# A change to a kernel

A Trainium2 kernel in Tile for eight cores. Each change is traced through the code before it is run; then its result is given, and at the end why.

## The inputs

From the reference program:

~~~python
kernel_name = 'mk_seq_postln_d2_jaxref_r4_33772b'
~~~

The reference program's inputs, by name, type and shape, before any split over the cores:

~~~text
L0_attn_x: bfloat16 [4, 1024, 256]
L0_attn_W_in: bfloat16 [1024, 256]
L0_attn_conv_w: bfloat16 [512, 1, 4]
L0_attn_conv_b: bfloat16 [512]
L0_attn_W_x: bfloat16 [96, 512]
L0_attn_W_dt: bfloat16 [512, 64]
L0_attn_b_dt: bfloat16 [512]
L0_attn_A_log: bfloat16 [512, 16]
L0_attn_W_out: bfloat16 [256, 512]
L0_ffn_w1: bfloat16 [1024, 256]
L0_ffn_b1: bfloat16 [1024]
L0_ffn_w2: bfloat16 [256, 1024]
L0_ffn_b2: bfloat16 [256]
L1_attn_Wq: bfloat16 [256, 256]
L1_attn_Wk: bfloat16 [256, 256]
L1_attn_Wv: bfloat16 [256, 256]
L1_attn_Wo: bfloat16 [256, 256]
L1_attn_bo: bfloat16 [256]
L1_ffn_router_W: bfloat16 [256, 15]
L1_ffn_router_b: bfloat16 [15]
L1_ffn_sW1: bfloat16 [256, 256]
L1_ffn_sb1: bfloat16 [256]
L1_ffn_sW2: bfloat16 [256, 256]
L1_ffn_sb2: bfloat16 [256]
L1_ffn_eW1: bfloat16 [15, 256, 256]
L1_ffn_eb1: bfloat16 [15, 256]
L1_ffn_eW2: bfloat16 [15, 256, 256]
L1_ffn_eb2: bfloat16 [15, 256]
~~~

## The kernel

This version passes the check below.

~~~python
import numpy as np
import ml_dtypes
import concourse.bass as bass
import concourse.tile as tile
from concourse import mybir
from concourse.libnrt import PhysicalAddress, get_dma_mask_from_physical, logical_to_physical_core_id
f32 = mybir.dt.float32
bf = mybir.dt.bfloat16
A = mybir.ActivationFunctionType
ALU = mybir.AluOpType
AX = mybir.AxisListType
f16 = mybir.dt.float16
NEG = -1.0e30
EPS = 1e-5
DVE_C = ()
SAFE = 75.0
FILL = 1900
FILL_T = 1400
TW = 2560
def input_shard_spec():
    return {
        "L0_attn_x": (("core_a", "core_b"), None, None),
        "L0_attn_W_dt": ("hbm", None),
        "L0_attn_b_dt": ("hbm",),
        "L0_attn_A_log": ("hbm", None),
    }
def _tables():
    a = np.arange(128)[:, None]
    b = np.arange(128)[None, :]
    t = np.zeros((2, 128, 20, 128), np.float32)
    for p in range(2):
        tri = np.where(a <= b, 0.0, NEG)
        band = np.where((a <= b) & (a >= b - 64), 0.0, NEG)
        prev = np.where(a >= b + 64, 0.0, NEG)
        for v in range(2):
            t[p, :, v] = tri
            t[p, :, 2 + v] = 0.0 if p == 1 else NEG
            t[p, :, 4 + v] = band
            t[p, :, 6 + v] = prev
            t[p, :, 8 + v] = band
            t[p, :, 10 + v] = prev if p == 1 else NEG
        t[p, :, 12] = tri.T
        t[p, :, 13] = band.T
        t[p, :, 14] = 0.0 if p == 1 else NEG
        t[p, :, 15] = prev.T
        t[p, :, 16] = prev.T if p == 1 else NEG
        t[p, :, 17] = 1.0
        h = np.arange(128) // 16
        t[p, :, 18, 0] = np.where(h % 2 == 0, 0.25, 0.0)
        t[p, :, 18, 1] = np.where(h % 2 == 1, 0.25, 0.0)
        for i in range(8):
            t[p, :, 18, 8 + i] = h == i
    oh = np.zeros((16, 16, 128), np.float32)
    for e in range(16):
        oh[e, e, :] = 1.0
    bft = ml_dtypes.bfloat16
    return np.eye(128, dtype=np.float32).astype(bft), t.astype(bft), oh.astype(bft)
def kernel(tc, ins, outs):
    nc = tc.nc
    idn, tabs, onehot = _tables()
    id_d = nc.inline_tensor(idn, "idn")
    tab_d = nc.inline_tensor(tabs, "tabs")
    oh_d = nc.inline_tensor(onehot, "onehot")
    out = outs[0]
    x_in = ins["L0_attn_x"]
    bc_d = nc.dram_tensor("bc_scratch", [32, 1024], f16)
    from contextlib import ExitStack
    with ExitStack() as st:
        st.enter_context(nc.allow_low_precision("16-bit operands, fp32 accumulation"))
        cst = st.enter_context(tc.sbuf_pool(name="cst", bufs=1))
        wk = st.enter_context(tc.sbuf_pool(name="wk", bufs=2))
        nat = st.enter_context(tc.sbuf_pool(name="nat", bufs=1))
        pp = st.enter_context(tc.psum_pool(name="pp", bufs=1))
        mam = st.enter_context(tc.sbuf_pool(name="mam", bufs=1))
        fst = ExitStack()
        fr = fst.enter_context(tc.sbuf_pool(name="fr", bufs=1))
        PB = {"mm": 3, "yacc": 1, "acc": 2, "S": 2}
        def ptile(tag, shape=(128, 512), dt=f32):
            return pp.tile(list(shape), dt, name=tag, tag=tag, bufs=PB[tag])
        def act_copy(o, i):
            nc.scalar.activation(o, i, A.Copy)
        def dve_copy(o, i):
            nc.vector.tensor_copy(o, i)
        ET = mybir.EngineType
        cols = [0.0]
        def mm_(o_, lhsT, rhs, **kw):
            n_ = 1
            for d_ in rhs.shape[1:]:
                n_ *= d_
            cols[0] += n_ * rhs.shape[0] / 128.0
            nc.tensor.matmul(o_, lhsT=lhsT, rhs=rhs, **kw)
        zt = cst.tile([128, 512], bf, name="zt")
        nc.vector.memset(zt[:], 0.0)
        def filler(o_, n, start):
            for i in range(n):
                mm_(o_, lhsT=zt[:, 0:128], rhs=zt[:], start=start, stop=start)
        def fill_to(o_, target, start=False):
            while cols[0] < target:
                filler(o_, 1, start)
            cols[0] = 0.0
        st.enter_context(tc.manual_schedule(engines={ET.PE, ET.Activation, ET.DVE, ET.Pool, ET.SP}))
        identt = cst.tile([128, 128], bf, name="identt")
        ident = identt[:]
        identh = cst.tile([128, 128], f16, name="identh")
        win = fr.tile([128, 6, 256], bf, name="win")
        W_in = ins["L0_attn_W_in"]
        xn = fr.tile([128, 8, 256], bf, name="xn")
        cw = cst.tile([128, 4, 4], bf, name="cw")
        cb = cst.tile([128, 4], bf, name="cb")
        wx = fr.tile([96, 512], bf, name="wx")
        alog = cst.tile([128, 2, 16], bf, name="alog")
        wdt = fr.tile([128, 2, 64], bf, name="wdt")
        bdt = cst.tile([128, 2], bf, name="bdt")
        wout = nat.tile([128, 2, 512], bf, name="wout")
        xown = cst.tile([128, 4, 256], bf, name="xown")
        tab = cst.tile([128, 20, 128], bf, name="tab")
        w1n = nat.tile([128, 8, 256], bf, name="w1n")
        w2n = nat.tile([128, 2, 1024], bf, name="w2n")
        qkvo_n = nat.tile([128, 4, 2, 256], bf, name="qkvo_n")
        rows = cst.tile([1, 1024 + 256 * 4 + 16], bf, name="rows")
        eb1 = cst.tile([16, 256], bf, name="eb1")
        rw = cst.tile([128, 2, 15], bf, name="rw")
        oh = cst.tile([16, 16, 128], bf, name="oh")
        eb2 = cst.tile([15, 256], bf, name="eb2")
        ew = {}
        def x_load(eng, a, n):
            eng.dma_start(out=xn[:, a:a + n, :], in_=x_in[0, a * 128:(a + n) * 128, :].rearrange("(b p) h -> p b h", p=128))
        nc.scalar.dma_start(out=ident, in_=id_d[:, :])
        nc.sync.dma_start(out=win[:, 0:4, :], in_=W_in[0:512, :].rearrange("(t p) h -> p t h", p=128))
        x_load(nc.scalar, 0, 2)
        nc.sync.dma_start(out=cw[:], in_=ins["L0_attn_conv_w"].rearrange("(t p) o k -> p t (o k)", p=128))
        nc.scalar.dma_start(out=cb[:], in_=ins["L0_attn_conv_b"].rearrange("(t p) -> p t", p=128))
        nc.sync.dma_start(out=wx[:], in_=ins["L0_attn_W_x"][:, :])
        nc.scalar.dma_start(out=alog[:], in_=ins["L0_attn_A_log"].rearrange("(t p) n -> p t n", p=128))
        nc.sync.dma_start(out=wdt[:], in_=ins["L0_attn_W_dt"].rearrange("(t p) r -> p t r", p=128))
        nc.scalar.dma_start(out=bdt[:], in_=ins["L0_attn_b_dt"].rearrange("(t p) -> p t", p=128))
        x_load(nc.sync, 2, 6)
        nc.sync.dma_start(out=w1n[:], in_=ins["L0_ffn_w1"].rearrange("(t p) d -> p t d", p=128))
        nc.sync.dma_start(out=w2n[:], in_=ins["L0_ffn_w2"].rearrange("(t p) d -> p t d", p=128))
        par_s = nc.sync.partition_id() % 2
        par_v = nc.vector.partition_id() % 2
        nc.sync.dma_start(out=win[:, 4:6, :], in_=W_in[bass.ds(par_s * 256 + 512, 256), :].rearrange("(t p) h -> p t h", p=128))
        woi = ins["L0_attn_W_out"].rearrange("(t p) d -> p t d", p=128)
        ro = {}
        def loads_a():
            for s_, off in ((0, par_s * 256), (1, (1 - par_s) * 256)):
                nc.sync.dma_start(out=wout[:, :, s_ * 256:(s_ + 1) * 256], in_=woi[:, :, bass.ds(off, 256)])
            for i, nm in enumerate(("Wq", "Wk", "Wv", "Wo")):
                nc.sync.dma_start(out=qkvo_n[:, i], in_=ins["L1_attn_" + nm].rearrange("(t p) d -> p t d", p=128))
            nc.sync.dma_start(out=xown[:], in_=x_in[0, :, :].rearrange("(j two p) h -> two p j h", p=128, two=2)[bass.ds(par_s, 1), :, :, :].rearrange("o p j h -> p (o j) h"))
            nc.sync.dma_start(out=tab[:], in_=tab_d[bass.ds(par_s, 1), :, :, :].rearrange("o p a b -> p (o a) b"))
            pos = 0
            for nm, src, n in (("b1", ins["L0_ffn_b1"], 1024), ("b2", ins["L0_ffn_b2"], 256), ("bo", ins["L1_attn_bo"], 256),
                               ("sb2", ins["L1_ffn_sb2"], 256), ("rb", ins["L1_ffn_router_b"], 15)):
                nc.sync.dma_start(out=rows[0:1, pos:pos + n], in_=src.rearrange("(o n) -> o n", o=1))
                ro[nm] = rows[0:1, pos:pos + n]
                pos += n if n != 15 else 16
        def loads_b():
            nc.sync.dma_start(out=rw[:], in_=ins["L1_ffn_router_W"].rearrange("(t p) e -> p t e", p=128))
            nc.sync.dma_start(out=oh[:], in_=oh_d[:, :, :])
            nc.sync.dma_start(out=eb1[0:15, :], in_=ins["L1_ffn_eb1"][:, :])
            nc.sync.dma_start(out=eb1[15:16, :], in_=ins["L1_ffn_sb1"].rearrange("(o n) -> o n", o=1))
            nc.sync.dma_start(out=eb2[:], in_=ins["L1_ffn_eb2"][:, :])
        def loads_c():
            fst.close()
            late = st.enter_context(tc.sbuf_pool(name="late", bufs=1, reuse_waits="tile"))
            ew[1] = late.tile([128, 16, 2, 256], bf, name="ew1")
            ew[2] = late.tile([128, 16, 2, 256], bf, name="ew2")
            for dst, a_, b_ in ((ew[1], "eW1", "sW1"), (ew[2], "eW2", "sW2")):
                nc.sync.dma_start(out=dst[:, 0:15].rearrange("p e t h -> p (e t) h"), in_=ins["L1_ffn_" + a_].rearrange("e (t p) h -> p (e t) h", p=128))
                nc.sync.dma_start(out=dst[:, 15], in_=ins["L1_ffn_" + b_].rearrange("(t p) h -> p t h", p=128))
        ones_row = tab[0:1, 17, :]
        def transpose_to(dst, srcs, width=128, eng=dve_copy, parts=128, tag="mm"):
            dt = srcs[0].dtype
            ps = ptile(tag, (128, len(srcs), 128), dt)
            idt = ident if dt == bf else identh[:]
            for i, s in enumerate(srcs):
                w = s.shape[0]
                nc.tensor.transpose(ps[0:s.shape[1], i, 0:w], s, idt[0:w, 0:w])
            def fin(e=None):
                (e or eng)(dst, ps[0:parts, :, 0:width])
            if eng is None:
                return fin
            fin()
        half = cst.tile([128, 1], f32, name="half")
        xT = fr.tile([128, 2, 8, 128], bf, name="xT")
        winT = fr.tile([128, 2, 6, 128], bf, name="winT")
        wxT = fr.tile([128, 4, 96], bf, name="wxT")
        wdtT = fr.tile([64, 2, 128], bf, name="wdtT")
        cdiag = fr.tile([128, 4, 4, 128], bf, name="cdiag")
        cwf = cst.tile([128, 4, 4], f32, name="cwf")
        cbf = cst.tile([128, 4], f32, name="cbf")
        bdtf = cst.tile([128, 2], f32, name="bdtf")
        Aneg = cst.tile([128, 2, 16], f32, name="Aneg")
        xs = fr.tile([128, 4, 1028], f16, name="xs")
        xc = fr.tile([128, 4, 1024], f16, name="xc")
        res = cst.tile([128, 2, 1024], f16, name="res")
        xd = fr.tile([96, 1024], f16, name="xd")
        delta = cst.tile([128, 2, 1024], f32, name="delta")
        du = cst.tile([128, 2, 1024], f16, name="du")
        xTf = xT[:].rearrange("p k b l -> p k (b l)")
        def xs_mm(t, a, n, eng):
            ps = ptile("mm", (128, n))
            for k in range(2):
                mm_(ps[:], lhsT=winT[:, k, t, :], rhs=xTf[:, k, a:a + n], start=k == 0, stop=k == 1)
            eng(xs[:, t, 3 + a:3 + a + n], ps[:])
        def conv_mm(t, a, n, tag="mm"):
            ps = ptile(tag, (128, n))
            for k in range(4):
                mm_(ps[:], lhsT=cdiag[:, t, k, :], rhs=xs[:, t, a + k:a + k + n], start=k == 0, stop=k == 3)
            nc.scalar.activation(xc[:, t, a:a + n], ps[:], A.Silu, bias=cbf[:, t:t + 1])
        def xdbl_mm(a, n):
            ps = ptile("acc", (128, n))
            for t in range(4):
                mm_(ps[0:96, :], lhsT=wxT[:, t, :], rhs=xc[:, t, a:a + n], start=t == 0, stop=t == 3)
            nc.vector.tensor_copy(xd[:, a:a + n], ps[0:96, :])
            nc.sync.dma_start(out=bc_d[:, a:a + n], in_=xd[64:96, a:a + n])
        def delta_mm(t, a, n):
            ps = ptile("mm", (128, n))
            mm_(ps[:], lhsT=wdtT[:, t, :], rhs=xd[0:64, a:a + n], start=True, stop=True)
            nc.scalar.activation(delta[:, t, a:a + n], ps[:], A.Softplus, bias=bdtf[:, t:t + 1])
        def du_mul(t, a, n):
            nc.vector.tensor_tensor(du[:, t, a:a + n], delta[:, t, a:a + n], xc[:, bass.ds(par_v * 2 + t, 1), a:a + n].rearrange("p o l -> p (o l)"), ALU.mult)
        def res_mm(t, a, n):
            ps = ptile("mm", (128, n))
            for k in range(2):
                mm_(ps[:], lhsT=winT[:, k, 4 + t, :], rhs=xTf[:, k, a:a + n], start=k == 0, stop=k == 1)
            nc.scalar.activation(res[:, t, a:a + n], ps[:], A.Silu)
        fp = ptile("yacc")
        filler(fp[:], 9, True)
        nc.gpsimd.memset(half[:], -0.5)
        for t in range(4):
            nc.gpsimd.memset(xs[:, t, 0:3], 0.0)
        nc.scalar.activation(Aneg[:], alog[:], A.Exp)
        al = cst.tile([128, 10], f32, name="al")
        w1s = w1n[:].rearrange("p t d -> p (t d)").bitcast(f16).rearrange("p (t d) -> p t d", t=8)
        w2s = w2n[:].rearrange("p t d -> p (t d)").bitcast(f16).rearrange("p (t d) -> p t d", t=2)
        warm = cst.tile([128, 1], f32, name="warm")
        nc.scalar.activation(warm[:], half[:], A.Silu)
        nc.gpsimd.tensor_copy(cwf[:], cw[:])
        nc.gpsimd.tensor_copy(cbf[:], cb[:])
        nc.gpsimd.tensor_copy(bdtf[:], bdt[:])
        nc.gpsimd.tensor_scalar(Aneg[:], Aneg[:], -1.0, None, ALU.mult)
        transpose_to(winT[:, 0, 0:4], [win[:, t, 0:128] for t in range(4)], eng=act_copy)
        transpose_to(winT[:, 1, 0:4], [win[:, t, 128:256] for t in range(4)], eng=act_copy)
        transpose_to(xT[:, :, 0:2, :], [xn[:, b, k * 128:(k + 1) * 128] for k in range(2) for b in range(2)], eng=None)(
            lambda o, i: nc.vector.tensor_copy(o, i.rearrange("p (k b) l -> p k b l", k=2)))
        for t in range(4):
            for k in range(4):
                nc.vector.tensor_scalar(cdiag[:, t, k, :], ident, cwf[:, t, k:k + 1], None, ALU.mult)
            xs_mm(t, 0, 256, act_copy if t % 2 else dve_copy)
        filler(fp[:], 2, True)
        for t in range(4):
            conv_mm(t, 0, 256, tag="mm")
        transpose_to(wxT[:], [wx[:, t * 128:(t + 1) * 128] for t in range(4)], width=96, tag="S")
        transpose_to(wdtT[:], [wdt[:, t, :] for t in range(2)], parts=64, tag="S")
        nc.vector.tensor_copy(identh[:], ident)
        filler(fp[:], 3, True)
        nc.vector.tensor_reduce(al[:, 0:8], w1n[:], AX.X, ALU.add, apply_absolute_value=True)
        nc.vector.tensor_scalar(al[:, 0:8], al[:, 0:8], 1.0 / 256, None, ALU.mult)
        xdbl_mm(0, 256)
        nc.vector.tensor_reduce(al[:, 8:10], w2n[:], AX.X, ALU.add, apply_absolute_value=True)
        nc.vector.tensor_scalar(al[:, 8:10], al[:, 8:10], 1.0 / 1024, None, ALU.mult)
        nc.gpsimd.tensor_scalar(w1n[:], w1n[:], 3.0e38, 1.0, ALU.mult, ALU.min)
        for t in range(8):
            nc.gpsimd.tensor_scalar(w1s[:, t], w1n[:, t], -1.0, al[:, t:t + 1], ALU.max, ALU.mult)
        nc.gpsimd.tensor_scalar(w2n[:], w2n[:], 3.0e38, 1.0, ALU.mult, ALU.min)
        for t in range(2):
            nc.gpsimd.tensor_scalar(w2s[:, t], w2n[:, t], -1.0, al[:, 8 + t:9 + t], ALU.max, ALU.mult)
        filler(fp[:], 3, True)
        for t in range(2):
            delta_mm(t, 0, 256)
        filler(fp[:], 5, True)
        for t in range(2):
            du_mul(t, 0, 256)
        KVW = 256 + 272 + 2
        ysend = cst.tile([128, 4, 256], bf, name="ysend")
        yrecv = cst.tile([128, 4, 256], bf, name="yrecv")
        ykeep = cst.tile([128, 4, 256], bf, name="ykeep")
        kvown = cst.tile([128, 4, KVW], f16, name="kvown")
        kvrecv = cst.tile([128, 5, KVW], f16, name="kvrecv")
        osend = cst.tile([128, 4, 256], bf, name="osend")
        okown = cst.tile([128, 2], f32, name="okown")
        okall = cst.tile([128, 8, 2], f32, name="okall")
        oall = nc.dram_tensor("oall", [4, 8, 128, 256], bf)
        oall2 = nc.dram_tensor("oall2", [4, 8, 128, 256], bf)
        nc.gpsimd.memset(kvrecv[:, 0, :], 0.0)
        coll = st.enter_context(tc.collective(replica_groups=[list(range(8))], shared_outs=[yrecv[:], kvrecv[:, 1:5], okall[:], oall[:, :, :, :], oall2[:, :, :, :]], sems=17))
        sems = list(coll.sems)
        def pair_send(dst, src, sem):
            for arm in tc.SwitchCoreId([mybir.EngineType.Pool], n=128):
                r = arm.logical % 8
                phys = logical_to_physical_core_id(arm.logical - r + (r ^ 1), arm.node_id_4, trn_type="TRN2")
                pa = PhysicalAddress.from_phys(phys)
                coll.remote_dma(dst, src, remote_sem=sem, dma_engine_mask=get_dma_mask_from_physical(arm.pa.phys, phys), pid=pa.pnc, routing_id=pa.rid)
            coll.wait_inc(sem, 16, acquire=[dst], expected_ns=2500)
        hst = cst.tile([128, 2, 16], f32, name="hst")
        free = dict(PB)
        def acq(tag):
            while free[tag] == 0:
                yield
            free[tag] -= 1
        def rel(tag):
            free[tag] += 1
        def ln_a(src):
            stt = wk.tile([128, 6], f32, name="ln_st", tag="ln_st", bufs=4)
            mv = wk.tile([128, 2], f32, name="ln_mv", tag="ln_mv", bufs=4)
            rs = wk.tile([128, 1], f32, name="ln_rs", tag="ln_rs", bufs=4)
            nc.vector.bn_stats(stt[:], src)
            nc.vector.bn_aggr(mv[:], stt[:])
            nc.vector.tensor_scalar(rs[:], mv[:, 1:2], EPS, None, ALU.add)
            nc.gpsimd.tensor_tensor(rs[:], rs[:], half[:], ALU.pow)
            return mv, rs
        def ln_b(dst, src, mr):
            nc.vector.tensor_scalar(dst, src, mr[0][:, 0:1], mr[1][:], ALU.subtract, ALU.mult)
        def to_T(dst, src):
            return transpose_to(dst, [src[:, k * 128:(k + 1) * 128] for k in range(2)], eng=None)
        LC = 256
        NS = 64
        bcg, yacc, dpt, dat, hct = {}, {}, {}, {}, {}
        def mamba_load(c):
            c0 = c * LC
            for g in range(4):
                b_ = mam.tile([128, 4, LC], f16, name="brep", tag="brep", bufs=6)
                c_ = mam.tile([128, 4, LC], f16, name="crep", tag="crep", bufs=6)
                nc.sync.dma_start(out=b_[:], in_=bc_d[4 * g:4 * g + 4, c0:c0 + LC].unsqueeze(0).broadcast_to((128, 4, LC)))
                nc.sync.dma_start(out=c_[:], in_=bc_d[16 + 4 * g:20 + 4 * g, c0:c0 + LC].unsqueeze(0).broadcast_to((128, 4, LC)))
                bcg[c, g] = (b_, c_)
        def m_dbu(p):
            c, pr = divmod(p, 8)
            brep = bcg[c, pr // 2][0]
            dbt = wk.tile([128, 2, 2, LC], f16, name="dbt", tag="dbt", bufs=3)
            n0 = (pr % 2) * 2
            (nc.gpsimd if pr % 4 == 3 else nc.vector).tensor_tensor(
                dbt[:], du[:, :, c * LC:(c + 1) * LC].unsqueeze(1).broadcast_to((128, 2, 2, LC)),
                brep[:, n0:n0 + 2, :].unsqueeze(2).broadcast_to((128, 2, 2, LC)), ALU.mult)
            dpt[p] = dbt
        def m_exp(s):
            c, n = divmod(s, 16)
            da = wk.tile([128, 2, LC], f16, name="da", tag="da", bufs=10)
            for t in range(2):
                nc.scalar.activation(da[:, t], delta[:, t, c * LC:(c + 1) * LC], A.Exp, scale=Aneg[:, t, n:n + 1])
            dat[s] = da
        def m_main(s):
            c, n = divmod(s, 16)
            h = wk.tile([128, 2, LC], bf, name="h", tag="h", bufs=3)
            da, dps = dat.pop(s), dpt[s // 2][:, s % 2]
            for t in range(2):
                init = 0.0 if c == 0 else hst[:, t, n:n + 1]
                nc.vector.tensor_tensor_scan(h[:, t], da[:, t], dps[:, t], init, ALU.mult, ALU.add)
            if c < 3:
                nc.gpsimd.tensor_copy(hst[:, :, n], h[:, :, LC - 1])
            hc = wk.tile([128, 2, LC], bf, name="hc", tag="hc", bufs=4)
            nc.gpsimd.tensor_tensor(hc[:], h[:], bcg[c, n // 4][1][:, n % 4].unsqueeze(1).broadcast_to((128, 2, LC)), ALU.mult)
            hct[s] = hc
        def m_y(s):
            c, n = divmod(s, 16)
            if n == 0:
                yacc[c] = ptile("yacc", (128, 2, LC))
            mm_(yacc[c][:].rearrange("p t l -> p (t l)"), lhsT=ident, rhs=hct.pop(s)[:].rearrange("p t l -> p (t l)"), start=n == 0, stop=n == 15)
        def m_out(c):
            yv = yacc[c][:].rearrange("p t (two l) -> p t two l", two=2)
            rv = res[:, :, c * LC:(c + 1) * LC].rearrange("p t (two l) -> p t two l", two=2)
            for dst, sel in ((ysend, 1 - par_v), (ykeep, par_v)):
                nc.vector.tensor_tensor(dst[:, c, :].rearrange("p (t l) -> p t l", t=2), yv[:, :, bass.ds(sel, 1)].rearrange("p t o l -> p t (o l)"),
                                        rv[:, :, bass.ds(sel, 1)].rearrange("p t o l -> p t (o l)"), ALU.mult)
        woutT = cst.tile([128, 4, 256], bf, name="woutT")
        w1T = cst.tile([128, 2, 8, 128], f16, name="w1T")
        w2T = cst.tile([128, 8, 256], f16, name="w2T")
        qkvoT = cst.tile([128, 4, 2, 256], bf, name="qkvoT")
        qmask = cst.tile([128, 2], f32, name="qmask")
        expctl = {"hold": False}
        def gen_pro():
            transpose_to(xT[:, 0, 2:8, :], [xn[:, b, 0:128] for b in range(2, 8)])
            yield
            transpose_to(xT[:, 1, 2:8, :], [xn[:, b, 128:256] for b in range(2, 8)])
            yield
            for t in range(4):
                xs_mm(t, 256, 384, act_copy)
                if t % 2:
                    yield
            for t in range(4):
                xs_mm(t, 640, 384, dve_copy if t % 2 else act_copy)
                if t % 2:
                    yield
            for k in range(2):
                transpose_to(winT[:, k, 4:6], [win[:, 4 + t, k * 128:(k + 1) * 128] for t in range(2)])
            expctl["hold"] = True
            yield
            for t in range(4):
                conv_mm(t, 256, 384)
                if t % 2:
                    yield
            for t in range(4):
                conv_mm(t, 640, 384)
                if t % 2:
                    yield
            xdbl_mm(256, 384)
            for c in range(2):
                for t in range(2):
                    res_mm(t, c * 512, 512)
            xdbl_mm(640, 384)
            mamba_load(1)
            yield
            for a_ in (256, 640):
                for t in range(2):
                    delta_mm(t, a_, 384)
            expctl["hold"] = False
            yield
            for t in range(2):
                du_mul(t, 256, 384)
            yield
            for t in range(2):
                du_mul(t, 640, 384)
            mark["pro"] = True
        mark = {}
        def gen_weights():
            for o in range(2):
                transpose_to(woutT[:, :, o * 128:(o + 1) * 128], [wout[:, o, t * 128:(t + 1) * 128] for t in range(4)], eng=act_copy)
                yield
            for k in range(2):
                for g in range(2):
                    transpose_to(w1T[:, k, 4 * g:4 * g + 4], [w1s[:, 4 * g + t, k * 128:(k + 1) * 128] for t in range(4)], eng=act_copy if g else dve_copy)
                    yield
            for o in range(2):
                for g in range(2):
                    transpose_to(w2T[:, 4 * g:4 * g + 4, o * 128:(o + 1) * 128], [w2s[:, o, (4 * g + t) * 128:(4 * g + t + 1) * 128] for t in range(4)], eng=act_copy if g else dve_copy)
                    yield
            nc.vector.tensor_copy(qmask[:], tab[:, 18, 0:2])
            for n_, i in enumerate((1, 2, 0, 3)):
                for f in range(2):
                    transpose_to(qkvoT[:, i, :, f * 128:(f + 1) * 128], [qkvo_n[:, i, f, k * 128:(k + 1) * 128] for k in range(2)], eng=act_copy if f else dve_copy)
                yield
            mark["weights"] = True
        x2b, qm = {}, {}
        qabs = cst.tile([8, 2, 4], f32, name="qabs")
        nc.gpsimd.memset(kvown[:, :, 528:530], 0.0)
        def gen_front(j):
            while "weights" not in mark:
                yield
            yield from acq("acc")
            o = ptile("acc", (128, 256))
            mm_(o[:], lhsT=ident, rhs=xown[:, j, :], start=True, stop=False)
            for t in range(2):
                mm_(o[:], lhsT=ykeep[:, j, t * 128:(t + 1) * 128], rhs=woutT[:, t, :], start=False, stop=False)
            for t in range(2):
                mm_(o[:], lhsT=yrecv[:, j, t * 128:(t + 1) * 128], rhs=woutT[:, 2 + t, :], start=False, stop=t == 1)
            mr = ln_a(o[:])
            yield
            x1 = wk.tile([128, 256], f16, name="x1", tag="x1")
            ln_b(x1[:], o[:], mr)
            rel("acc")
            x1T = wk.tile([128, 2, 128], f16, name="x1T", tag="x1T")
            yield
            yield from acq("mm")
            to_T(x1T[:], x1)(dve_copy)
            rel("mm")
            yield
            yield from acq("mm")
            yield from acq("mm")
            hT = wk.tile([128, 8, 128], f16, name="hT", tag="hT")
            pss = []
            for g in range(2):
                ps = ptile("mm", (128, 4, 128))
                for m in range(4):
                    mm = 4 * g + m
                    mm_(ps[:, m, :], lhsT=ro["b1"][:, mm * 128:(mm + 1) * 128], rhs=ones_row, start=m == 0, stop=False)
                for m in range(4):
                    mm = 4 * g + m
                    for k in range(2):
                        mm_(ps[:, m, :], lhsT=w1T[:, k, mm, :], rhs=x1T[:, k, :], start=False, stop=m == 3 and k == 1)
                pss.append(ps)
            for g in range(2):
                nc.scalar.activation(hT[:, 4 * g:4 * g + 4, :], pss[g][:], A.Gelu)
            rel("mm")
            rel("mm")
            yield from acq("acc")
            o = ptile("acc", (128, 256))
            mm_(o[:], lhsT=ident, rhs=x1[:], start=True, stop=False)
            mm_(o[:], lhsT=ones_row, rhs=ro["b2"], start=False, stop=False)
            yield
            for k in range(8):
                mm_(o[:], lhsT=hT[:, k, :], rhs=w2T[:, k, :], start=False, stop=k == 7)
            mr = ln_a(o[:])
            yield
            x2 = cst.tile([128, 256], f16, name=f"x2_{j}")
            ln_b(x2[:], o[:], mr)
            rel("acc")
            x2b[j] = x2
            x2T = wk.tile([128, 2, 128], f16, name="x2T", tag="x2T")
            yield
            yield from acq("mm")
            to_T(x2T[:], x2)(dve_copy)
            rel("mm")
            yield
            kv = kvown[:, j, :]
            va = kv[:, 256:528].rearrange("p (h d) -> p h d", d=17)
            nc.gpsimd.tensor_copy(va[:, :, 16], tab[:, 17, 0:16])
            sq = wk.tile([128, 2, 2, 128], bf, name="sq", tag="sq")
            yield from acq("mm")
            ps = ptile("mm", (128, 2, 128))
            for f in range(2):
                for k in range(2):
                    mm_(ps[:, f, :], lhsT=qkvoT[:, 1, k, f * 128:(f + 1) * 128], rhs=x2T[:, k, :], start=(f == 0 and k == 0), stop=(f == 1 and k == 1))
            act_copy(kv[:, 0:256], ps[:].rearrange("p f q -> p (f q)"))
            nc.scalar.activation(sq[:, 0], ps[:], A.Square)
            rel("mm")
            yield from acq("mm")
            ps = ptile("mm", (128, 256))
            for k in range(2):
                mm_(ps[:], lhsT=x2T[:, k, :], rhs=qkvoT[:, 2, k, :], start=k == 0, stop=k == 1)
            act_copy(va[:, :, 0:16], ps[:].rearrange("p (h d) -> p h d", d=16))
            rel("mm")
            yield from acq("mm")
            ps = ptile("mm", (128, 2, 128))
            for f in range(2):
                for k in range(2):
                    mm_(ps[:, f, :], lhsT=qkvoT[:, 0, k, f * 128:(f + 1) * 128], rhs=x2T[:, k, :], start=(f == 0 and k == 0), stop=(f == 1 and k == 1))
            nc.scalar.activation(sq[:, 1], ps[:], A.Square)
            q = cst.tile([128, 2, 2, 128], f16, name=f"q_{j}")
            for v in range(2):
                nc.vector.tensor_scalar(q[:, v], ps[:], qmask[:, v:v + 1], None, ALU.mult)
            rel("mm")
            yield
            yield from acq("mm")
            ps = ptile("mm", (8, 2, 2, 128))
            mm_(ps[:].rearrange("p a f q -> p (a f q)"), lhsT=tab[:, 18, 8:16], rhs=sq[:].rearrange("p a f q -> p (a f q)"), start=True, stop=True)
            nc.vector.tensor_reduce(kv[0:8, 528:530], ps[:, 0], AX.X, ALU.max)
            nc.vector.tensor_reduce(qabs[:, :, j], ps[:, 1], AX.X, ALU.max)
            rel("mm")
            qm[j] = q
            send_kv(j)
            mark["kv", j] = True
        def gen_attn(j, at):
            while ("kv", j) not in mark:
                yield
            yield
            while j > 0 and ("attn", j - 1) not in mark:
                yield
            kprev = wk.tile([128, 264], f16, name="kprev", tag="kprev")
            nc.vector.tensor_copy(kprev[:, 0:128], kvrecv[:, bass.ds(par_v + j, 1), 128:256].rearrange("p o f -> p (o f)"))
            nc.vector.tensor_copy(kprev[:, 128:264], kvrecv[:, bass.ds(par_v + j, 1), 392:528].rearrange("p o f -> p (o f)"))
            yield from acq("acc")
            ov = ptile("acc", (128, 16, 17))
            work = []
            for rg in range(4):
                for i in range(j + 1):
                    work.append((rg, 0, i, 0 if i == j else None))
            for rg in range(4):
                work.append((rg, 1, j, 8 if j == 0 else 4))
            nw = len(work)
            pts = {}
            def pv(w):
                rg, f, vs, pT = pts.pop(w)
                for v in range(2):
                    hh = rg * 2 + v
                    for c in range(2):
                        mm_(ov[:, f * 8 + hh, :], lhsT=pT[:, c, v, :], rhs=vs[c][:, hh * 17:(hh + 1) * 17],
                                         start=w == 0 and v == 0 and c == 0, stop=w == nw - 1 and v == 1 and c == 1)
            for w, (rg, f, i, m) in enumerate(work):
                r0 = rg * 32
                rhs = qm[j][r0:r0 + 32, :, f, :]
                if f == 0:
                    ks = [kvown[:, i, 0:128], kvrecv[:, i + 1, 0:128]]
                    vs = [kvown[:, i, 256:392], kvrecv[:, i + 1, 256:392]]
                else:
                    ks = [kvown[:, j, 128:256], kprev[:, 0:128]]
                    vs = [kvown[:, j, 392:528], kprev[:, 128:264]]
                tag = "S"
                s = ptile(tag, (128, 2, 256))
                if m is not None:
                    mm_(s[:].rearrange("p a b -> p (a b)"), lhsT=ident, rhs=tab[:, m:m + 4, :].rearrange("p a b -> p (a b)"), start=True, stop=False)
                for c in range(2):
                    mm_(s[:, c, :].rearrange("p (v q) -> p v q", v=2), lhsT=ks[c][r0:r0 + 32, :], rhs=rhs, start=m is None and c == 0, stop=c == 1, tile_position=(r0, 0))
                if w > 1:
                    pv(w - 2)
                pT = wk.tile([128, 2, 2, 128], bf, name="pT", tag="pT", bufs=4)
                nc.scalar.activation(pT[:].rearrange("p c v q -> p (c v q)"), s[:].rearrange("p a b -> p (a b)"), A.Exp)
                pts[w] = (rg, f, vs, pT)
                if w % 2 and not mark.get("tail"):
                    yield
            pv(nw - 2)
            pv(nw - 1)
            rc = wk.tile([128, 16], f32, name="rc16", tag="rc16")
            nc.vector.reciprocal(rc[:], ov[:, :, 16])
            nc.vector.tensor_tensor(at[:].rearrange("p (h d) -> p h d", d=16), ov[:, :, 0:16], rc[:].unsqueeze(2).broadcast_to((128, 16, 16)), ALU.mult)
            rel("acc")
            mark["attn", j] = True
        def attn_slow(j, at):
            for h in range(16):
                f, hh = h // 8, h % 8
                rg, v = hh // 2, hh % 2
                r0 = rg * 32
                ql = qm[j][r0:r0 + 32, v, f, :]
                ks = []
                if h < 8:
                    for i in range(j + 1):
                        ks.append((kvown[:, i, :], 12 if i == j else None))
                    for i in range(j + 1):
                        ks.append((kvrecv[:, i + 1, :], 14 if i == j else None))
                else:
                    kp = wk.tile([128, KVW], f16, name="kprevs", tag="kprevs", bufs=1)
                    nc.vector.tensor_copy(kp[:], kvrecv[:, bass.ds(par_v + j, 1), :].rearrange("p o f -> p (o f)"))
                    ks = [(kvown[:, j, :], 13), (kp[:], 16 if j == 0 else 15)]
                nk = len(ks)
                ss = []
                mx = wk.tile([128, 2], f32, name="mx", tag="mx")
                for a in range(0, nk, 4):
                    s = ptile("S", (128, 4, 128))
                    part = ks[a:a + 4]
                    for i, (buf, m) in enumerate(part):
                        last = i == len(part) - 1
                        mm_(s[:, i, :], lhsT=ql, rhs=buf[r0:r0 + 32, f * 128:(f + 1) * 128], start=i == 0, stop=last and m is None, tile_position=(r0, 0))
                        if m is not None:
                            mm_(s[:, i, :], lhsT=ident, rhs=tab[:, m, :], start=False, stop=last)
                    nc.vector.tensor_reduce(mx[:, a // 4:a // 4 + 1], s[:, 0:len(part), :], AX.XY, ALU.max, negate=True)
                    ss.append((s, len(part)))
                if len(ss) == 2:
                    nc.vector.tensor_tensor(mx[:, 0:1], mx[:, 0:1], mx[:, 1:2], ALU.min)
                ov = ptile("acc", (128, 17))
                for a, (s, w) in enumerate(ss):
                    pr = wk.tile([128, 4, 128], bf, name="pr", tag="pr", bufs=1)
                    nc.scalar.activation(pr[:, 0:w, :], s[:, 0:w, :], A.Exp, bias=mx[:, 0:1])
                    pT = wk.tile([128, 2, 2, 128], bf, name="pT", tag="pT", bufs=4)
                    pTv = pT[:].rearrange("p c v q -> p (c v) q")
                    transpose_to(pTv[:, 0:w, :], [pr[:, i, :] for i in range(w)])
                    for i in range(w):
                        mm_(ov[:], lhsT=pTv[:, i, :], rhs=ks[4 * a + i][0][:, 256 + h * 17:256 + (h + 1) * 17], start=a == 0 and i == 0, stop=4 * a + i == nk - 1)
                rc = wk.tile([128, 1], f32, name="rc", tag="rc")
                nc.vector.reciprocal(rc[:], ov[:, 16:17])
                nc.vector.tensor_scalar(at[:, h * 16:(h + 1) * 16], ov[:, 0:16], rc[:], None, ALU.mult)
        def gen_moe(j, at, dst, sem, tail=False):
            aT = wk.tile([128, 2, 128], f16, name="aT", tag="aT")
            yield
            yield from acq("mm")
            to_T(aT[:], at)(dve_copy)
            rel("mm")
            yield
            yield from acq("acc")
            o = ptile("acc", (128, 256))
            mm_(o[:], lhsT=ident, rhs=x2b[j][:], start=True, stop=False)
            mm_(o[:], lhsT=ones_row, rhs=ro["bo"], start=False, stop=False)
            for k in range(2):
                mm_(o[:], lhsT=aT[:, k, :], rhs=qkvoT[:, 3, k, :], start=False, stop=k == 1)
            mr = ln_a(o[:])
            yield
            x3 = wk.tile([128, 256], f16, name="x3", tag="x3")
            ln_b(x3[:], o[:], mr)
            rel("acc")
            x3T = wk.tile([128, 2, 128], f16, name="x3T", tag="x3T")
            yield
            yield from acq("mm")
            to_T(x3T[:], x3)(dve_copy)
            rel("mm")
            yield
            yield from acq("mm")
            lg = ptile("mm", (128, 15))
            mm_(lg[:], lhsT=ones_row, rhs=ro["rb"], start=True, stop=False)
            for k in range(2):
                mm_(lg[:], lhsT=x3T[:, k, :], rhs=rw[:, k, :], start=False, stop=k == 1)
            m8 = wk.tile([128, 8], f32, name="m8", tag="m8")
            nc.vector.max(m8[:], lg[:])
            nm = wk.tile([128, 2], f32, name="nm", tag="nm")
            nc.vector.tensor_scalar(nm[:, 0:1], m8[:, 0:1], -1.0, None, ALU.mult)
            ex = wk.tile([128, 15], f32, name="ex", tag="ex")
            yield
            nc.scalar.activation(ex[:], lg[:], A.Exp, bias=nm[:, 0:1], accum_out=nm[:, 1:2])
            nc.vector.reciprocal(nm[:, 1:2], nm[:, 1:2])
            keep = wk.tile([128, 15], f32, name="keep", tag="keep")
            nc.vector.tensor_scalar(keep[:], lg[:], m8[:, 2:3], nm[:, 1:2], ALU.is_ge, ALU.mult)
            rel("mm")
            cwt = wk.tile([128, 16], bf, name="cwt", tag="cwt")
            nc.vector.tensor_tensor(cwt[:, 0:15], keep[:], ex[:], ALU.mult)
            nc.gpsimd.tensor_copy(cwt[:, 15:16], tab[:, 17, 0:1])
            cT = wk.tile([16, 128], bf, name="cT", tag="cT")
            yield
            yield from acq("mm")
            ps = ptile("mm", (16, 128), bf)
            nc.tensor.transpose(ps[:], cwt[:], ident)
            nc.vector.tensor_copy(cT[:], ps[:])
            rel("mm")
            yield
            crp = wk.tile([128, 16, 128], bf, name="crp", tag="crp", bufs=1)
            for g in range(4):
                yield from acq("mm")
                ps = ptile("mm", (128, 4, 128))
                for e in range(4):
                    mm_(ps[:, e, :], lhsT=oh[:, 4 * g + e, :], rhs=cT[:], start=e == 0, stop=e == 3)
                (dve_copy if tail and g % 2 else act_copy)(crp[:, 4 * g:4 * g + 4, :], ps[:])
                rel("mm")
                if g % 2 and not tail:
                    yield
            yield from acq("acc")
            o = ptile("acc", (128, 256))
            mm_(o[:], lhsT=ident, rhs=x3[:], start=True, stop=False)
            mm_(o[:], lhsT=ones_row, rhs=ro["sb2"], start=False, stop=False)
            mm_(o[:], lhsT=cT[0:15, :], rhs=eb2[:], start=False, stop=False)
            hms = {}
            def second(e):
                hm = hms.pop(e)
                for a in range(2):
                    for k in range(2):
                        mm_(o[:], lhsT=hm[:, a, k, :], rhs=ew[2][:, e + a, k, :], start=False, stop=(e == 14 and a == 1 and k == 1))
            for e in range(0, 16, 2):
                tag = "S"
                ps = ptile(tag, (128, 2, 2, 128))
                for m in range(2):
                    mm_(ps[:, :, m, :], lhsT=eb1[:, m * 128:(m + 1) * 128], rhs=oh[:, e:e + 2, :], start=m == 0, stop=False)
                    for a in range(2):
                        for k in range(2):
                            mm_(ps[:, a, m, :], lhsT=ew[1][:, e + a, k, m * 128:(m + 1) * 128], rhs=x3T[:, k, :], start=False, stop=(m == 1 and a == 1 and k == 1))
                if e > 2:
                    second(e - 4)
                hm = wk.tile([128, 2, 2, 128], bf, name="hm", tag="hm", bufs=3)
                hms[e] = hm
                cb_ = crp[:, e:e + 2, :].unsqueeze(2).broadcast_to((128, 2, 2, 128))
                if tail:
                    nc.scalar.activation(hm[:], ps[:], A.Relu)
                    nc.vector.tensor_tensor(hm[:], hm[:], cb_, ALU.mult)
                elif e % 6 == 4:
                    for a in range(2):
                        nc.vector.scalar_tensor_tensor(hm[:, a], ps[:, a], 0.0, crp[:, e + a, :].unsqueeze(1).broadcast_to((128, 2, 128)), ALU.max, ALU.mult)
                    yield
                else:
                    nc.scalar.activation(hm[:], ps[:], A.Relu)
                    nc.gpsimd.tensor_tensor(hm[:], hm[:], cb_, ALU.mult)
                    yield
            second(12)
            if not tail:
                yield
            second(14)
            mr = ln_a(o[:])
            yield
            ln_b(osend[:, j, :], o[:], mr)
            rel("acc")
            inc = coll.remote_dma_broadcast_einops(dst[j], osend[:, j, :], remote_sem=sem, repeat="R p f -> S R p f")
            coll.wait_inc(sem, inc, acquire=[dst[j]])
            nc.sync.dma_start(out=out[:, :, :].rearrange("b (j r) h -> j b r h", r=256)[j], in_=dst[j].rearrange("(b two) p h -> b (two p) h", two=2))
        def guard():
            qx = wk.tile([8, 2], f32, name="qx", tag="qx")
            km = wk.tile([8, 2], f32, name="km", tag="km")
            k2 = wk.tile([8, 2], f32, name="k2", tag="k2")
            okb = wk.tile([8, 2], bf, name="okb", tag="okb")
            nc.vector.tensor_reduce(qx[:], qabs[:], AX.X, ALU.max)
            nc.vector.tensor_reduce(km[:], kvown[0:8, :, 528:530].rearrange("p j f -> p f j"), AX.X, ALU.max)
            nc.vector.tensor_reduce(k2[:], kvrecv[0:8, 1:5, 528:530].rearrange("p j f -> p f j"), AX.X, ALU.max)
            nc.vector.tensor_tensor(km[:], km[:], k2[:], ALU.max)
            nc.vector.tensor_tensor(qx[:], qx[:], km[:], ALU.mult)
            nc.vector.tensor_scalar(okb[:], qx[:], 16.0 * SAFE * SAFE, None, ALU.is_le)
            ps = ptile("mm", (128, 2))
            mm_(ps[:], lhsT=tab[0:8, 17, :], rhs=okb[:], start=True, stop=True)
            nc.vector.tensor_reduce(okown[:, 0:1], ps[:], AX.X, ALU.add)
            nc.vector.tensor_copy(okown[:, 1:2], okown[:, 0:1])
            inc = coll.remote_dma_broadcast_einops(okall[:], okown[:], remote_sem=sems[16], repeat="R p f -> S p R f")
            coll.wait_inc(sems[16], inc, acquire=[okall[:]])
            tot = cst.tile([128, 1], f32, name="tot")
            nc.vector.tensor_reduce(tot[:], okall[:, :, 0], AX.X, ALU.add)
            flag = cst.tile([128, 1], mybir.dt.int32, name="flag")
            nc.vector.tensor_scalar(flag[:], tot[:], 127.5, None, ALU.is_ge)
            return flag
        def send_y(c):
            pair_send(yrecv[:, c:c + 1, :], ysend[:, c:c + 1, :], sems[c])
        def send_kv(c):
            pair_send(kvrecv[:, 1 + c:2 + c, :], kvown[:, c:c + 1, :], sems[4 + c])
        ats = {}
        def gen_post(c):
            m_out(c)
            send_y(c)
            yield
            yield
            yield from gen_front(c)
            if c == 3:
                mark["flag"] = guard()
            ats[c] = wk.tile([128, 256], f16, name="at", tag="at")
            yield from gen_attn(c, ats[c])
            while c > 0 and ("moe", c - 1) not in mark:
                yield
            yield from gen_moe(c, ats[c], oall, sems[8 + c], tail=bool(mark.get("tail")))
            mark["moe", c] = True
        mamba_load(0)
        loads_a()
        loads_b()
        active = [gen_pro(), gen_weights()]
        def advance():
            for g in list(active):
                try:
                    next(g)
                except StopIteration:
                    active.remove(g)
        ptr = {"exp": 0}
        def exps(upto):
            while ptr["exp"] <= min(upto, NS - 1) and (ptr["exp"] < 16 or "pro" in mark or not expctl["hold"]):
                m_exp(ptr["exp"])
                ptr["exp"] += 1
        exps(4)
        m_dbu(0)
        for s_ in range(NS):
            c, n = divmod(s_, 16)
            if s_ >= 2:
                m_y(s_ - 2)
            if s_ % 16 == 1 and s_ > 2:
                active.append(gen_post(c - 1))
            if s_ % 16 == 6 and 1 <= c <= 2:
                mamba_load(c + 1)
            if not expctl["hold"]:
                exps(s_ + 3 if c > 0 else s_ + 8)
            else:
                exps(s_)
            if s_ % 2 == 0 and s_ + 2 < NS and (s_ // 2 + 1) % 4 == 3:
                m_dbu(s_ // 2 + 1)
            m_main(s_)
            if s_ % 2 == 0 and s_ + 2 < NS and (s_ // 2 + 1) % 4 != 3:
                m_dbu(s_ // 2 + 1)
            advance()
            if s_ >= 2 and (s_ - 2) % 16 != 15:
                fill_to(yacc[(s_ - 2) // 16][:].rearrange("p t l -> p (t l)"), FILL)
            if "pro" in mark and not ew:
                loads_c()
        m_y(NS - 2)
        m_y(NS - 1)
        mark["tail"] = True
        active.append(gen_post(3))
        ft = ptile("yacc")
        while active:
            advance()
            fill_to(ft[:], FILL_T, True)
        def run(g):
            for _ in g:
                pass
        rv = nc.values_load(mark["flag"][0:1, 0:1], min_val=0, max_val=1)
        with tc.If(rv == 0):
            for j in range(4):
                at2 = wk.tile([128, 256], f16, name="at", tag="at")
                attn_slow(j, at2)
                run(gen_moe(j, at2, oall2, sems[12 + j], tail=True))
~~~

## The check

Each version is built for the chip and then run in the instruction-level simulator with its race detector on. The run must end, and the outputs must be finite and agree with the reference within bounds. A version can fail by a data race, a semaphore race, a deadlock, NaN or inf, wrong values, a read of memory that it has not written, or a refusal by the build. The simulator fills memory that was never written with NaN and refuses most reads of bytes that still belong to an earlier tile. Tile gives a tile its slot at its first write; tiles of one tag take their slots in the order in which the code first writes them, while other ready work may be reordered; a deadlock over slots is found when the kernel is built.

## Change 1, to the kernel above

~~~diff
--- before.py
+++ after.py
@@ -50,7 +50,7 @@
         t[p, :, 18, 1] = np.where(h % 2 == 1, 0.25, 0.0)
         for i in range(8):
             t[p, :, 18, 8 + i] = h == i
-    oh = np.zeros((16, 16, 128), np.float32)
+    oh = np.zeros((128, 16, 128), np.float32)
     for e in range(16):
         oh[e, e, :] = 1.0
     bft = ml_dtypes.bfloat16
@@ -117,11 +117,11 @@
         w1n = nat.tile([128, 8, 256], bf, name="w1n")
         w2n = nat.tile([128, 2, 1024], bf, name="w2n")
         qkvo_n = nat.tile([128, 4, 2, 256], bf, name="qkvo_n")
-        rows = cst.tile([1, 1024 + 256 * 4 + 16], bf, name="rows")
-        eb1 = cst.tile([16, 256], bf, name="eb1")
+        rows = cst.tile([128, 1024 + 256 * 4 + 16], bf, name="rows")
+        eb1 = cst.tile([128, 256], bf, name="eb1")
         rw = cst.tile([128, 2, 15], bf, name="rw")
-        oh = cst.tile([16, 16, 128], bf, name="oh")
-        eb2 = cst.tile([15, 256], bf, name="eb2")
+        oh = cst.tile([128, 16, 128], bf, name="oh")
+        eb2 = cst.tile([128, 256], bf, name="eb2")
         ew = {}
         def x_load(eng, a, n):
             eng.dma_start(out=xn[:, a:a + n, :], in_=x_in[0, a * 128:(a + n) * 128, :].rearrange("(b p) h -> p b h", p=128))
@@ -153,14 +153,14 @@
             for nm, src, n in (("b1", ins["L0_ffn_b1"], 1024), ("b2", ins["L0_ffn_b2"], 256), ("bo", ins["L1_attn_bo"], 256),
                                ("sb2", ins["L1_ffn_sb2"], 256), ("rb", ins["L1_ffn_router_b"], 15)):
                 nc.sync.dma_start(out=rows[0:1, pos:pos + n], in_=src.rearrange("(o n) -> o n", o=1))
-                ro[nm] = rows[0:1, pos:pos + n]
+                ro[nm] = rows[:, pos:pos + n]
                 pos += n if n != 15 else 16
         def loads_b():
             nc.sync.dma_start(out=rw[:], in_=ins["L1_ffn_router_W"].rearrange("(t p) e -> p t e", p=128))
             nc.sync.dma_start(out=oh[:], in_=oh_d[:, :, :])
             nc.sync.dma_start(out=eb1[0:15, :], in_=ins["L1_ffn_eb1"][:, :])
             nc.sync.dma_start(out=eb1[15:16, :], in_=ins["L1_ffn_sb1"].rearrange("(o n) -> o n", o=1))
-            nc.sync.dma_start(out=eb2[:], in_=ins["L1_ffn_eb2"][:, :])
+            nc.sync.dma_start(out=eb2[0:15, :], in_=ins["L1_ffn_eb2"][:, :])
         def loads_c():
             fst.close()
             late = st.enter_context(tc.sbuf_pool(name="late", bufs=1, reuse_waits="tile"))
@@ -169,7 +169,7 @@
             for dst, a_, b_ in ((ew[1], "eW1", "sW1"), (ew[2], "eW2", "sW2")):
                 nc.sync.dma_start(out=dst[:, 0:15].rearrange("p e t h -> p (e t) h"), in_=ins["L1_ffn_" + a_].rearrange("e (t p) h -> p (e t) h", p=128))
                 nc.sync.dma_start(out=dst[:, 15], in_=ins["L1_ffn_" + b_].rearrange("(t p) h -> p t h", p=128))
-        ones_row = tab[0:1, 17, :]
+        ones_row = tab[:, 17, :]
         def transpose_to(dst, srcs, width=128, eng=dve_copy, parts=128, tag="mm"):
             dt = srcs[0].dtype
             ps = ptile(tag, (128, len(srcs), 128), dt)
@@ -229,6 +229,9 @@
         fp = ptile("yacc")
         filler(fp[:], 9, True)
         nc.gpsimd.memset(half[:], -0.5)
+        nc.gpsimd.memset(rows[:], 0.0)
+        nc.gpsimd.memset(eb1[:], 0.0)
+        nc.gpsimd.memset(eb2[:], 0.0)
         for t in range(4):
             nc.gpsimd.memset(xs[:, t, 0:3], 0.0)
         nc.scalar.activation(Aneg[:], alog[:], A.Exp)
@@ -261,12 +264,6 @@
         xdbl_mm(0, 256)
         nc.vector.tensor_reduce(al[:, 8:10], w2n[:], AX.X, ALU.add, apply_absolute_value=True)
         nc.vector.tensor_scalar(al[:, 8:10], al[:, 8:10], 1.0 / 1024, None, ALU.mult)
-        nc.gpsimd.tensor_scalar(w1n[:], w1n[:], 3.0e38, 1.0, ALU.mult, ALU.min)
-        for t in range(8):
-            nc.gpsimd.tensor_scalar(w1s[:, t], w1n[:, t], -1.0, al[:, t:t + 1], ALU.max, ALU.mult)
-        nc.gpsimd.tensor_scalar(w2n[:], w2n[:], 3.0e38, 1.0, ALU.mult, ALU.min)
-        for t in range(2):
-            nc.gpsimd.tensor_scalar(w2s[:, t], w2n[:, t], -1.0, al[:, 8 + t:9 + t], ALU.max, ALU.mult)
         filler(fp[:], 3, True)
         for t in range(2):
             delta_mm(t, 0, 256)
@@ -415,6 +412,18 @@
             mark["pro"] = True
         mark = {}
         def gen_weights():
+            for g in range(2):
+                nc.scalar.activation(w1n[:, 4 * g:4 * g + 4], w1n[:, 4 * g:4 * g + 4], A.Sign)
+                yield
+            for g in range(2):
+                nc.scalar.activation(w2n[:, g], w2n[:, g], A.Sign)
+                yield
+            for t in range(8):
+                nc.vector.tensor_scalar(w1s[:, t], w1n[:, t], al[:, t:t + 1], None, ALU.mult)
+            yield
+            for t in range(2):
+                nc.vector.tensor_scalar(w2s[:, t], w2n[:, t], al[:, 8 + t:9 + t], None, ALU.mult)
+            yield
             for o in range(2):
                 transpose_to(woutT[:, :, o * 128:(o + 1) * 128], [wout[:, o, t * 128:(t + 1) * 128] for t in range(4)], eng=act_copy)
                 yield
@@ -433,6 +442,11 @@
                 yield
             mark["weights"] = True
         x2b, qm = {}, {}
+        cTs = [cst.tile([128, 128], bf, name=f"cT{i}") for i in range(2)]
+        qzs = [cst.tile([128, 4, 2, 2, 128], f16, name=f"qz{i}") for i in range(2)]
+        for i in range(2):
+            nc.gpsimd.memset(cTs[i][:], 0.0)
+            nc.gpsimd.memset(qzs[i][:], 0.0)
         qabs = cst.tile([8, 2, 4], f32, name="qabs")
         nc.gpsimd.memset(kvown[:, :, 528:530], 0.0)
         def gen_front(j):
@@ -529,6 +543,8 @@
             nc.vector.tensor_reduce(qabs[:, :, j], ps[:, 1], AX.X, ALU.max)
             rel("mm")
             qm[j] = q
+            for rg in range(4):
+                nc.sync.dma_start(out=qzs[j % 2][rg * 32:rg * 32 + 32, rg], in_=q[rg * 32:rg * 32 + 32])
             send_kv(j)
             mark["kv", j] = True
         def gen_attn(j, at):
@@ -559,7 +575,7 @@
                                          start=w == 0 and v == 0 and c == 0, stop=w == nw - 1 and v == 1 and c == 1)
             for w, (rg, f, i, m) in enumerate(work):
                 r0 = rg * 32
-                rhs = qm[j][r0:r0 + 32, :, f, :]
+                rhs = qzs[j % 2][:, rg, :, f, :]
                 if f == 0:
                     ks = [kvown[:, i, 0:128], kvrecv[:, i + 1, 0:128]]
                     vs = [kvown[:, i, 256:392], kvrecv[:, i + 1, 256:392]]
@@ -571,7 +587,7 @@
                 if m is not None:
                     mm_(s[:].rearrange("p a b -> p (a b)"), lhsT=ident, rhs=tab[:, m:m + 4, :].rearrange("p a b -> p (a b)"), start=True, stop=False)
                 for c in range(2):
-                    mm_(s[:, c, :].rearrange("p (v q) -> p v q", v=2), lhsT=ks[c][r0:r0 + 32, :], rhs=rhs, start=m is None and c == 0, stop=c == 1, tile_position=(r0, 0))
+                    mm_(s[:, c, :].rearrange("p (v q) -> p v q", v=2), lhsT=ks[c], rhs=rhs, start=m is None and c == 0, stop=c == 1)
                 if w > 1:
                     pv(w - 2)
                 pT = wk.tile([128, 2, 2, 128], bf, name="pT", tag="pT", bufs=4)
@@ -672,12 +688,12 @@
             cwt = wk.tile([128, 16], bf, name="cwt", tag="cwt")
             nc.vector.tensor_tensor(cwt[:, 0:15], keep[:], ex[:], ALU.mult)
             nc.gpsimd.tensor_copy(cwt[:, 15:16], tab[:, 17, 0:1])
-            cT = wk.tile([16, 128], bf, name="cT", tag="cT")
+            cT = cTs[j % 2]
             yield
             yield from acq("mm")
             ps = ptile("mm", (16, 128), bf)
             nc.tensor.transpose(ps[:], cwt[:], ident)
-            nc.vector.tensor_copy(cT[:], ps[:])
+            nc.vector.tensor_copy(cT[0:16, :], ps[:])
             rel("mm")
             yield
             crp = wk.tile([128, 16, 128], bf, name="crp", tag="crp", bufs=1)
@@ -694,7 +710,7 @@
             o = ptile("acc", (128, 256))
             mm_(o[:], lhsT=ident, rhs=x3[:], start=True, stop=False)
             mm_(o[:], lhsT=ones_row, rhs=ro["sb2"], start=False, stop=False)
-            mm_(o[:], lhsT=cT[0:15, :], rhs=eb2[:], start=False, stop=False)
+            mm_(o[:], lhsT=cT[:], rhs=eb2[:], start=False, stop=False)
             hms = {}
             def second(e):
                 hm = hms.pop(e)
~~~

### Trace

**Step 1. The diff, hunk by hunk.**
- `_tables`: the one-hot table grows from 16 to 128 rows; DRAM tensor `onehot`.
- Tiles `rows`, `eb1`, `oh`, `eb2` become 128 partitions tall with the same columns.
- `ro[nm]` becomes `rows[:, pos:pos + n]`, `eb2` loads into `[0:15]`, and `ones_row` is `tab[:, 17, :]`.
- Pool memsets of `rows`, `eb1`, `eb2` are added; the Pool clamps that wrote `w1n`/`w1s` and `w2n`/`w2s` are removed.
- `gen_weights` gains ACT `Sign` and DVE scaling, with six yields.
- New `cTs` (two [128,128] bf16) and `qzs` (two [128,4,2,2,128] f16), zeroed on Pool; tag `cT` leaves `wk`.
- `gen_front` gains four SP DMAs from `q` into `qzs[j % 2]`; `gen_attn` multiplies over 128 partitions without `tile_position`.
- `gen_moe` writes `cT[0:16, :]` and reads all of `cT` and `eb2`.

**Step 2. Biases over 128 partitions.** Is any row of `rows` read unwritten? `nc.gpsimd.memset(rows[:], 0.0)` covers 128 x 2064 elements. It is traced before `loads_a()`, whose DMAs then overwrite partition 0. Tile orders the overlapping writes in that order. `pos` runs 0, 1024, 1280, 1536, 1792; the last piece has 15 columns. `t[p, :, 17] = 1.0` makes `ones_row` one on every partition. So `ones_row` times `ro["b2"]` sums one real row and 127 zeros, and the `b1` product with operands swapped does the same.

**Step 3. One-hot, `eb1`, `eb2`.** `oh[e, e, :] = 1.0` runs over e = 0..15, so rows 16..127 are zero, and the load covers all 128. `eb1` is zeroed, then rows 0..14 and row 15 are loaded. `eb1` x `oh[:, e:e+2, :]` selects rows e and e+1 as before. For `eb2`, row 15 stays zero, so the 1 that `cwt[:, 15:16]` puts in `cT` row 15 adds nothing. Shapes are lhsT [128,128], rhs [128,256]. The values are unchanged.

**Step 4. `cTs`.** Rows 16..127 come from the Pool memset, traced before any generator runs. `nc.vector.tensor_copy(cT[0:16, :], ps[:])` reads a (16,128) PSUM tile into matching SBUF. For j = 0, 2 buffer 0 is used, for 1, 3 buffer 1. Block c waits for `("moe", c - 1)`, so its write is traced after the older reads, and Tile adds the write-after-read wait. The fallback branch reuses them serially.

**Step 5. Signs of the weights.** The old clamp gave min(3e38·w, 1), then max -1, times `al`: a sign times a scale for any weight not vanishingly small, and zero for zero. `A.Sign` gives the same. Could `al` be taken from signs rather than weights? Both `tensor_reduce` calls are traced before the generators start, so `Sign` waits for those DVE reads. The ranges are w1n 0:4, 4:8, then w2n 0, 1. Next `w1s[:, t]` overwrites slice t with equal addresses and equal 2-byte width. `w1s` is a view of `w1n`, so Tile sees the dependency. Transposes of `w1s` come after the scaling in the same generator. The six extra yields move `mark["weights"]` to about s_ = 20; `gen_front` polls that mark, so later is harmless.

**Step 6. Contents of `qzs`.** Destination `qzs[j % 2][rg*32:rg*32+32, rg]` is [32,2,2,128], and source `q[rg*32:...]` is [32,2,2,128]: axes v, f, q on both. The partition step stays in dim 0, as the Trainium skill's SBUF page requires. For rg = 0 rows 0..31 are filled, for rg = 3 rows 96..127; all else is zero from the memset. `rhs = qzs[j % 2][:, rg, :, f, :]` is [128,2,128], and `ks[c]` is [128,128]. The product keeps only rows r0..r0+31, which is the old slice.

Could 0 x NaN enter? `kvown[:, i, 0:256]` is written on all partitions by `act_copy`, `kvrecv` arrives whole or is memset at slot 0, and `kprev` copies it. All finite.

**Step 7. Reuse of `qzs`.** With two buffers for four blocks, is block 2's DMA traced before block 0's reads? Block 0 is appended at s_ = 17, reaches the front near 20 and `kv` near 31; its attention has 8 items, so it ends near 40. Block 2 is appended at 49 and writes near 61. Block 1's attention has 12 items and ends around 53, and block 3's write falls in the tail after s_ = 63. The reads precede the overwrite in program order, and Tile makes the DMA wait for PE. `attn_slow` reads `qm[j]`, which keeps its own tile.

**Step 8. PSUM flags and queues.** For an unmasked item c = 0 has `start` and c = 1 does not. By the Trainium skill's PSUM page the start clears the bank's bits, so c = 1 overwrites its untouched columns. With a mask, ident x `tab` starts and both add. Dropping the row tile only widens K.

The new SP DMAs wait on DVE's `q`, which depends on instructions traced earlier; every later SP DMA merely queues behind. No backward wait appears, so no cycle. The early Pool memsets wait on nothing.

**Step 9. Space.** Heights cost nothing. `qzs` add 2 x 4096 = 8192 B; `cTs` add 512 B and tag `cT` gives back 512 B. Per-partition totals before, at 32 B padding: `cst` 73,536, `wk` 53,184, `mam` 24,576, `nat` 14,336, `fr` 39,456; sum 205,088. `late` needs 32,768, after `fr` closes. After: 213,280 B, against 208 KiB = 212,992, which is 288 over. Without padding the sum is about 212,304, which is 688 under. The skill calls 208 KiB approximate. Also, the `gen_front` and `gen_moe` tags are first written after `fst.close()`; if slots are only taken then, the peak is lower. The printed lines do not decide this.

**Step 10. Weighing.** No race, stale byte or value change was found. The riskiest new access is the PE read of `qzs`, closed by the zeroing memset and the traced DMA order. The one open fault is a build refusal for space, on a margin of a few hundred bytes. The forecast is a pass, with H the alternative.

Verdict before the run: it passes the check (chance of passing: 62 in 100).

### Result

The version was refused by the build.

~~~text
ValueError: Not enough space for pool "fr" with 38.53125 kb per partition, max_allocated=0 in MemoryType.SB. There was 38.09375 kb per partition left
Pool allocated at kernel.py:87
~~~

## Trying a fix

Step 9 counted this overflow. Pool "fr" needs 38.53125 kb, 39,456 B; 38.09375 kb, 39,008 B, are left, so 448 B are missing once `qzs` adds 8192 B. Tag `kprev` holds two 528 B buffers for blocks whose attention runs serially; giving up one supplies enough.

~~~diff
--- before.py
+++ after.py
@@ -554,5 +554,5 @@
             while j > 0 and ("attn", j - 1) not in mark:
                 yield
-            kprev = wk.tile([128, 264], f16, name="kprev", tag="kprev")
+            kprev = wk.tile([128, 264], f16, name="kprev", tag="kprev", bufs=1)
             nc.vector.tensor_copy(kprev[:, 0:128], kvrecv[:, bass.ds(par_v + j, 1), 128:256].rearrange("p o f -> p (o f)"))
             nc.vector.tensor_copy(kprev[:, 128:264], kvrecv[:, bass.ds(par_v + j, 1), 392:528].rearrange("p o f -> p (o f)"))
~~~

One `kprev` buffer frees 528 B, or 544 B padded, against 448 B missing. `late` needs less than `fr` held, so it fits too. Block j writes `kprev` only after `("attn", j - 1)` is marked, when every older read is already traced, so the wait for the slot points backwards and makes no cycle. The margin is 80 to 96 B. The remaining risk is a fault in the new `qzs` DMAs or sign code that the refusal hid. Chance of passing: 77 in 100.

The patched version passed the check.

The run confirms that one `kprev` slot frees enough room and that the refusal hid no second fault that the check reports; the patched version was not run on a chip. The patch cures the fault and keeps all of the change. Block j's copies into `kprev` come after the last reads of block j - 1, as they did with two buffers. The run does not show the 80 to 96 B margin itself.

## Why change 1 failed

The rule that decides, borne out by the refusal and the passing run, is that a pool must fit whole beside the full sizes of the pools already open. Before the change the kernel needed 205,088 B of the 212,832 B that the padded sums imply, so 7,744 B were spare. Growth of 8192 B exceeds that; `cTs` and the dropped tag `cT` cancel out.

On a chip. The build refuses this version, so no program exists and nothing reaches a chip.

The trace in hindsight. Step 9 went wrong in its use of a correct sum. Its padded sum came out over 208 KiB, yet it set an unpadded sum beside it and called the matter open.

The padded pool totals, with the room left, account for 212,832 B, which is 160 B less than 212,992. So 448 B were missing, where step 9 had counted 288. What takes those 160 B is not printed. The skill's "≈208 KiB" gave no ground for assuming extra room.

The step also supposed that slots taken after `fst.close()` might lower the peak. The build refused `fr` beside the full sizes of the other pools, whose tags include ones first written much later. Since `late` needs only 32,768 B, less than `fr`, the peak is with `fr`.

Step 7's times are also off: counting the yields puts block 0's `kv` mark at s_ = 28, not 31, and the end of its attention at 33, not 40. Block 1's attention ends at 50, not 53, and block 2 writes at 59, not 61. The order that the step concludes from them still holds.

Step 10 therefore ranked a computed overflow below a pass.

To carry over. When a change adds persistent tiles to a nearly full SBUF, add up every pool at its full padded size (all tags times `bufs`) together with the larger of the pools that replace each other, and treat a padded sum above the usable size as a refusal.
